# Layer-0 scale maxima for b0 and W_self0: the partition spread moved from GpSimd to a TensorE ones-matmul, with the row sums issued earlier

A Trainium2 kernel in raw Bass, reviewed for correctness before it was run.

## The reference

~~~python
import numpy as np
import jax
import jax.numpy as jnp
def _softmax(x, axis=-1):
    return jax.nn.softmax(x, axis=axis)
def _gelu(x):
    return jax.nn.gelu(x, approximate=True)
def _silu(x):
    return jax.nn.silu(x)
def _sigmoid(x):
    return jax.nn.sigmoid(x)
def _layernorm(x, axis=-1, eps=1e-05):
    m = jnp.mean(x, axis=axis, keepdims=True)
    v = jnp.var(x, axis=axis, keepdims=True)
    return (x - m) / jnp.sqrt(v + eps)
def _scatter_add(tgt, idx, src, axis=0):
    return tgt.at[idx].add(src)
def _segment_sum(src, seg, n):
    return jax.ops.segment_sum(src, seg, n)
kernel_name = 'mk_gnn_resnorm_d1_gnn_r8_fbd0d4'
def setup_inputs(seed: int=0):
    np.random.seed(seed)
    _w = jnp.asarray
    def _rec_inputs():
        import jax
        import jax.numpy as jnp
        _gk = jax.random.key(seed)
        x = -0.0002117 + 1 * jax.random.normal(jax.random.fold_in(_gk, 1), (1250, 1024), jnp.float32)
        src = jax.random.randint(jax.random.fold_in(_gk, 2), (40000,), 0, 1250, jnp.int32)
        dst = jnp.minimum((1250 * jax.random.uniform(jax.random.fold_in(_gk, 3), (40000,)) ** 2.0).astype(jnp.int32), 9999)
        _o = jnp.argsort(dst, stable=True)
        src = src[_o]
        dst = dst[_o]
        return (x, src, dst)
    x, src, dst = _rec_inputs()
    def _L0_gnn_setup():
        import jax, jax.numpy as jnp
        import numpy as np
        N_NODES = 3125
        N_EDGES = 50000
        D = 1024
        def _sage_layer(h, edge_src, edge_dst, deg_inv, W_self, W_neigh, b):
            msg = h[edge_src]
            agg = jax.ops.segment_sum(msg, edge_dst, num_segments=h.shape[0])
            mean = agg * deg_inv[:, None]
            return h @ W_self + mean @ W_neigh + b
        key = jax.random.key(seed)
        ks = jax.random.split(key, 8)
        s = 1.0 / np.sqrt(D)
        return {'x': jax.random.normal(ks[0], (N_NODES, D), dtype=jnp.float32), 'edge_src': jax.random.randint(ks[1], (N_EDGES,), 0, N_NODES, dtype=jnp.int32), 'edge_dst': jax.random.randint(ks[2], (N_EDGES,), 0, N_NODES, dtype=jnp.int32), 'W_self0': jax.random.normal(ks[3], (D, D), dtype=jnp.float32) * s, 'W_neigh0': jax.random.normal(ks[4], (D, D), dtype=jnp.float32) * s, 'b0': jnp.zeros((D,), dtype=jnp.float32), 'W_self1': jax.random.normal(ks[5], (D, D), dtype=jnp.float32) * s, 'W_neigh1': jax.random.normal(ks[6], (D, D), dtype=jnp.float32) * s, 'b1': jnp.zeros((D,), dtype=jnp.float32)}
    _L0_gnn_all = _L0_gnn_setup()
    _L0_gnn_in = {k: v for k, v in _L0_gnn_all.items() if k in ('W_self0', 'W_neigh0', 'b0', 'W_self1', 'W_neigh1', 'b1')}
    del _L0_gnn_all
    return {'x': x, 'src': src, 'dst': dst, 'L0_gnn_W_self0': _L0_gnn_in['W_self0'], 'L0_gnn_W_neigh0': _L0_gnn_in['W_neigh0'], 'L0_gnn_b0': _L0_gnn_in['b0'], 'L0_gnn_W_self1': _L0_gnn_in['W_self1'], 'L0_gnn_W_neigh1': _L0_gnn_in['W_neigh1'], 'L0_gnn_b1': _L0_gnn_in['b1']}
def reference(x, src, dst, L0_gnn_W_self0, L0_gnn_W_neigh0, L0_gnn_b0, L0_gnn_W_self1, L0_gnn_W_neigh1, L0_gnn_b1):
    import jax
    import jax.numpy as jnp
    def _L0_gnn_ref(x, edge_src, edge_dst, W_self0, W_neigh0, b0, W_self1, W_neigh1, b1):
        import jax, jax.numpy as jnp
        import numpy as np
        N_NODES = 3125
        N_EDGES = 50000
        D = 1024
        def _sage_layer(h, edge_src, edge_dst, deg_inv, W_self, W_neigh, b):
            msg = h[edge_src]
            agg = jax.ops.segment_sum(msg, edge_dst, num_segments=h.shape[0])
            mean = agg * deg_inv[:, None]
            return h @ W_self + mean @ W_neigh + b
        N = x.shape[0]
        deg = jax.ops.segment_sum(jnp.ones_like(edge_dst, dtype=x.dtype), edge_dst, num_segments=N)
        deg_inv = 1.0 / jnp.maximum(deg, 1.0)
        h = jax.nn.relu(_sage_layer(x, edge_src, edge_dst, deg_inv, W_self0, W_neigh0, b0))
        out = _sage_layer(h, edge_src, edge_dst, deg_inv, W_self1, W_neigh1, b1)
        return out
    x = _layernorm(x + _L0_gnn_ref(x, src, dst, L0_gnn_W_self0, L0_gnn_W_neigh0, L0_gnn_b0, L0_gnn_W_self1, L0_gnn_W_neigh1, L0_gnn_b1), axis=-1)
    return x
_drawn_inputs = setup_inputs
def setup_inputs(seed=0):
    import zlib
    import numpy as np
    out = dict(_drawn_inputs(seed))
    spreads = {'L0_gnn_b0': (0.0, 0.1), 'L0_gnn_b1': (0.0, 0.1)}
    factors = {}
    for name, (base, spread) in spreads.items():
        noise = np.random.default_rng([zlib.crc32(name.encode()), seed]).standard_normal(out[name].shape)
        drawn = base * np.exp(spread * noise) if base else spread * noise
        out[name] = jnp.asarray(drawn.astype(out[name].dtype))
    for name, factor in factors.items():
        out[name] = (out[name] * factor).astype(out[name].dtype)
    return out
~~~

## The kernel before

This version passed the check below.

Parts that the change does not touch are left out, as marked.

~~~python
from contextlib import ExitStack
import concourse.bass as bass
from concourse import mybir
ALU = mybir.AluOpType
ACT = mybir.ActivationFunctionType
AX = mybir.AxisListType
F32 = mybir.dt.float32
F16 = mybir.dt.float16
BF16 = mybir.dt.bfloat16
I32 = mybir.dt.int32
U16 = mybir.dt.uint16
RMAX = bass.bass_isa.ReduceOp.max
P = 128
WIN = 24
CK = 2
GR = 2
RING = 4
HOT = 8
LOT = 8
def gnn_kernel(nc, x, src, dst, Wn0, Ws0, b0, Wn1, Ws1, b1, out):
    N, D = x.shape
    E = src.shape[0]
    TP = 128
    EP = 125
    JT = -(-N // TP)
    NP = JT * TP
    LAST = N - (JT - 1) * TP
    KT = D // P
    HD = D // 2
    GE = CK * EP
    NG = E // GE
    NWIN = -(-N // WIN)
    NPAD = NP
    HN = JT * WIN
    assert TP == P and NWIN * WIN <= NPAD and D == P * KT and E == GE * NG and HD <= 512 and HN <= 512
    CH = [420, 420, N - 840]
    CO = [0, 420, 840]
    CD = [420, 420, NP - 840]
    DEG = (6, 7, 2)
    SELF = (4, 5, 3)
    BLK = JT * P
    RE = GR * GE
    NR = NG // GR
    GT = 8
    EARLY = 1
    FRONT = 7
    IT = JT // 2
    KEPT = KT - 1
    FIRST = GT * (JT - 1)
    MORE = 3 * GT
    assert FIRST + 2 * GT + (KEPT - 1) // 2 * MORE == NG
    SAME = 7
    HK = KT // 2
    ITEMS = 7
    SLOTS = 8
# ... lines 56 to 62 left out
    SUMS = {5: 0, 6: 1, 3: 2, 7: 3}
# ... lines 64 to 71 left out
    TORDER = (1, 2, 3, 7, 5, 6, 4)
    STEP7 = ((0, 1), (2, 3), (4, 5, 6), ())
    TILES_B = [t for p in range(1, IT) for t in (p, p + IT)] + [0, IT]
# ... lines 75 to 82 left out
    with ExitStack() as ctx:
        def sb(name, shape, dt):
            return ctx.enter_context(nc.sbuf_tensor(name, shape, dt))
        def sem(name):
            return ctx.enter_context(nc.semaphore(name))
# ... lines 88 to 91 left out
        A = sb("A", [P, JT, NPAD], U16)
# ... lines 93 to 107 left out
        S = sb("S", [P, 64], F32)
        nwin_i = sb("nwin_i", [1, 2], I32)
        SG = sb("SG", [P, 2, GR], F32)
# ... lines 111 to 114 left out
        ps = ctx.enter_context(nc.psum_tensor("ps", [P, 8, 512], F32))
# ... lines 116 to 120 left out
        AF = A[:].bitcast(F16)
        A32 = A[:].bitcast(I32)
        QH = HOT * CK * HN
# ... lines 124 to 127 left out
        H = [zflat[:, 2 * k * BLK:2 * (k + 1) * BLK].bitcast(F32) for k in range(KT)]
# ... lines 129 to 132 left out
        WSCUT = 4 * HK * HD
# ... lines 134 to 153 left out
        partial = nc.dram_tensor("partial", [JT, TP, D], F32).ap()
# ... lines 155 to 159 left out
        unread = xz[:, 16 * D:17 * D]
        selfb = wn[:].rearrange("p k h d -> p (k h d)").bitcast(F32)[:, 0:KEPT * N]
        b1bc = zflat[0:TP, 2 * KT * BLK:2 * KT * BLK + 2 * D].bitcast(F32)
        xres = [scratch[0:TP, 2 * i * D:2 * (i + 1) * D].bitcast(F32) for i in range(2)]
        def yrow(p, r):
            if p == 0:
                return xres[r]
            home = wnflat[0:TP] if r == 0 else wsflat[0:TP, WSCUT:]
            return home[:, 2 * p * D:2 * (p + 1) * D].bitcast(F32)
        def raw(w, k, n=1):
            return w[:, k + 1:k + 1 + n].rearrange("p k h d -> p k (h d)").bitcast(F32)
        diags = wn[:, KT].rearrange("p h d -> p (h d)").bitcast(F32)[:, 0:2 * P].rearrange("p (i c) -> p i c", i=2)
        rounded = scratch[0:TP, 0:NPAD]
        left = scratch[0:TP, NPAD:2 * NPAD]
        rest = nc.dram_tensor("rest", [TP, JT, NPAD], F16).ap()
        slices = lohot[0:TP].rearrange("p s c n -> p (s c n)")[:, 0:2 * CD[2]].rearrange("p (i n) -> p i n", i=2)
        def bank(b, n=2):
            return ps[:, b:b + n, :].rearrange("p b c -> p (b c)")
        col = {}
        def c(name, rows=P):
            i = col.setdefault(name, len(col))
            assert i < 64, name
# ... lines 182 to 259 left out
        part_out = [sem(f"part_out{i}") for i in range(2)]
        part_in = [sem(f"part_in{i}") for i in range(IT)]
        y_acc = sem("y_acc")
        rest_made = sem("rest_made")
        rest_step = sem("rest_step")
        rest_stored = sem("rest_stored")
        rest_in = [sem(f"rest_in{i}") for i in range(2)]
        rest_used = sem("rest_used")
        block = ctx.enter_context(nc.Block())
        WN = {"wn0": (wn, ws, Wn0), "ws0": (ws, ws, Ws0)}
        ORDER = ["b0", "ws0", "wn1", "ws1"]
        SPLIT = ["wn0", "ws0", "wn1", "ws1"]
        MC = {"x": 0} | {n: JT + KT * m for m, n in enumerate(SPLIT)}
        def load_weights(eng, name):
            _, buf, dram = WN[name]
            d = dram.rearrange("(k p) d -> p k d", p=P)
            for k in range(0, KT, 2):
                landed = wn0_in[k // 2] if name == "wn0" else w_in[name]
                eng.dma_start(raw(buf, k, 2), d[:, k:k + 2, :]).then_inc(landed, 16)
        def low_part(eng, name, k):
            n = SPLIT.index(name)
            eng.wait_ge(w_high, n * KT + k + 1)
            w, wr, _ = WN[name]
            eng.scalar_tensor_tensor(w[:, bass.ds(k, 1), 1, :].rearrange("p k d -> p (k d)"),
                                     wr[:, bass.ds(k + 1, 1)].rearrange("p k h d -> p (k h d)").bitcast(F32),
                                     c("s_" + name),
                                     w[:, bass.ds(k, 1), 0, :].rearrange("p k d -> p (k d)"),
                                     ALU.mult, ALU.subtract).then_inc(w_low, 1)
        UNITS, TILES = 3, 3 + 3 * KT
# ... lines 289 to 329 left out
        def _(sp):
# ... lines 331 to 337 left out
            load_weights(sp, "wn0")
            sp.dma_start(b0c[:], b0.rearrange("(f p) -> p f", p=P), allow_slow_non_contiguous=True).then_inc(b0_in, 16)
            sp.wait_ge(w_low, KT)
            load_weights(sp, "ws0")
# ... lines 342 to 374 left out
            for u in range(HK, HK + 2):
                load_raw(sp, 1, u)
            sp.wait_ge(z_low, 4 * IT)
            for n in range(2):
                load_x(n)
# ... lines 380 to 389 left out
            for r in range(2):
                sp.wait_ge(part_out[r], 16 * (IT - 1))
            for p in range(1, IT):
                for r in range(2):
                    sp.dma_start(yrow(p, r), partial[p + r * IT]).then_inc(part_in[p], 16)
            for n in range(JT):
                p, r = n // 2, n % 2
# ... lines 397 to 408 left out
            for r in range(2):
                sp.wait_ge(o_stored[r], 16 * (IT + 1))
        @block.gpsimd
        def _(pool):
# ... lines 413 to 423 left out
            pool.iota(iota_lo[:], [[1, P]], base=0, channel_multiplier=0,
                      allow_small_or_imprecise_dtypes=True).then_inc(consts_ready, 1)
            pool.iota(iota_q[:], [[1, HN]], base=0, channel_multiplier=0,
                      allow_small_or_imprecise_dtypes=True).then_inc(consts_ready, 1)
            pool.memset(A32, 0).then_inc(A_zeroed, 1)
            pool.wait_ge(table_ready, 1)
# ... lines 430 to 437 left out
            def adds(i):
# ... lines 439 to 441 left out
                for r in range(LOT):
                    add(LOT * i + r, r % RING, isinstance(i, int) and i == 0 and r == 0, bases[r])
            def low_ws0(k, step):
                v = ws[:, bass.ds(k + 1, 1)].rearrange("p k h d -> p (k h d)").bitcast(F32)
# ... lines 446 to 448 left out
                else:
                    pool.wait_ge(ws0_scaled, k + 1)
                    pool.tensor_tensor(ws[:, bass.ds(k, 1), 1, :].rearrange("p k d -> p (k d)"), v,
                                       ws[:, bass.ds(k, 1), 0, :].rearrange("p k d -> p (k d)"),
                                       ALU.subtract).then_inc(w_low, 1)
            def spread(n):
                pool.wait_ge(maxes_ready, n + 1)
                pool.partition_all_reduce(c("all" + ORDER[n]), c("max" + ORDER[n]), P, RMAX).then_inc(max_spread, 1)
            pool.wait_ge(A_zeroed, 1)
            spread(0)
            adds(0)
            adds(1)
            spread(1)
            adds(2)
            pool.wait_ge(scale_ready, 3)
            with pool.Fori(3, 6) as i:
                adds(i)
                for m in range(2):
                    low_ws0(i - 3, m)
            with pool.Fori(6, NG // LOT) as i:
                adds(i)
            with pool.If(nwin > 1):
                with pool.Fori(1, nwin) as w:
                    with pool.Fori(0, NG // RING) as i:
                        for r in range(RING):
                            add(w * NG + RING * i + r, r, False, w * (WIN // 2))
            spread(2)
            spread(3)
            pool.wait_ge(unit_ready, 3 * (KT - 1))
            for k in range(KT):
                ins = pool.memset(H[k][:, N:NP], 0.0)
            ins.then_inc(h_tail_zero, 1)
            pool.wait_ge(b1_in, 16)
            def residual(n):
                pool.wait_ge(x_again[n % 2], 16 * (n // 2 + 1))
                pool.tensor_tensor(xres[n % 2], xres[n % 2], b1bc, ALU.add).then_inc(xb_ready, 1)
            for n in range(JT):
                residual(n)
        @block.tensor
        def _(pe):
# ... lines 489 to 496 left out
            pe.matmul(ps[:, 5, 0:2 * NG], ones[0:NR, :], eb.rearrange("p a g h -> p (a g h)"), start=True,
                      stop=True).then_inc(edges_spread, 1)
            def count(s, r, slot, banks):
                pe.wait_ge(onehots_made, s + 1)
# ... lines 501 to 530 left out
            def spread_diag(m):
                pe.wait_ge(diag_ready, m + 1)
                pe.matmul(ps[:, 7, m * P:(m + 1) * P], ones[:], diags[:, m, :], start=True,
                          stop=True).then_inc(diag_spread, 1)
            for j in range(3):
                turn(j)
# ... lines 537 to 548 left out
            def panel(i, r, lhs, w, layer):
                t = 2 * i + r
                if layer == 0 and isinstance(t, int) and t < 2:
                    pe.wait_ge(panel_out, JT if t else FRONT)
                else:
                    pe.wait_ge(panel_out, (1 + layer) * JT + t - 1)
                if layer == 1 and isinstance(t, int) and t == 1:
                    pe.wait_ge(pre_ready, 3 * KT)
                s0, n = groups_of(t)
                for k in range(KT):
                    if layer == 0:
                        late = KT // 2 if isinstance(t, int) and t == 1 else 0
                        for g in range(max(k - late, 0) * n // (KT - late), max(k + 1 - late, 0) * n // (KT - late)):
                            count(s0 + g, at(s0, g, RING), at(s0, g, HOT), RING)
                        if isinstance(i, int) and t == 0:
                            pe.wait_ge(w_low, k + 1)
                    elif isinstance(i, int) and t == 0:
                        pe.wait_ge(h_low, 3 * (k + 1))
                        pe.wait_ge(w_low, 2 * KT + k + 1)
                    for a, bs in ((0, (0, 1)), (1, (0,))):
                        for b in bs:
                            for half in range(2):
                                ins = pe.matmul(ps[0:TP, 2 * r + half, :], lhs(a, k, t),
                                                w[:, k, b, half * HD:(half + 1) * HD],
                                                start=(k == 0 and a == 0 and b == 0),
                                                stop=(k == KT - 1 and a == 1))
                ins.then_inc(panel_ready, 1)
            def node_tiles(lhs, w, layer):
                for r in range(2):
                    panel(0, r, lhs, w, layer)
                with pe.Fori(1, IT - 1 + layer) as i:
                    for r in range(2):
                        panel(i, r, lhs, w, layer)
                if layer == 0:
                    for r in range(2):
                        panel(IT - 1, r, lhs, w, layer)
            pe.wait_ge(table_ready, 1)
            nwin = pe.value_load(nwin_i[0:1, 0:1], min_val=1, max_val=NWIN)
            node_tiles(lambda a, k, t: xT[a][:, k, bass.ds(t * TP, TP)], wn, 0)
            def self_part(f, n, b, counts, start, many):
                for k in range(KT):
                    for g in range(start + (KT * n + k) * many // (3 * KT), start + (KT * n + k + 1) * many // (3 * KT)):
                        count(counts + g, g % RING, g % HOT, RING)
                    if isinstance(f, int) and f == 1 and n == 0:
                        pe.wait_ge(w_low, KT + k + 1)
                    for a, h in ((0, 0), (0, 1), (1, 0)):
# ... lines 595 to 631 left out
            def neighbours(with_rest):
                for n in range(3):
                    if DEG[n] < 3:
                        pe.wait_ge(self_kept, 3 * KEPT)
                    for j in range(JT):
                        if with_rest:
                            r = slice_in(pe, n, j)
                            pe.matmul(ps[:, DEG[n], 0:CD[n]], ones16[0:TP, :], r[:, 0:CD[n]], start=(j == 0),
                                      stop=False).then_inc(rest_used, 1)
                        ins = pe.matmul(ps[:, DEG[n], 0:CD[n]], ones16[0:TP, :], AF[0:TP, j, CO[n]:CO[n] + CD[n]],
                                        start=(j == 0 and not with_rest), stop=(j == JT - 1))
# ... lines 643 to 656 left out
            def product(phase, e):
# ... lines 658 to 660 left out
                if phase == 0:
                    if m == 1 and p >= 2:
                        pe.wait_ge(z_low, 4 * (p - 1))
                    if m in (6, 3, 7):
                        pe.wait_ge(kept_ready, KEEP7.index((p, {6: 1, 3: 5, 7: 6}[m])) + 1)
                    if m == 4:
                        pe.wait_ge(c_made, MADE3.index((p, 7)) + 1)
                else:
                    if m == 1 and p >= 2:
# ... lines 670 to 677 left out
                for k in range(HK):
                    for a, bs in ((0, (0, 1)), (1, (0,))):
                        for w in bs:
                            ins = pe.matmul(ps[:, b, :], slot[:, k, a, :], Tm[m][:, k, w, :],
                                            start=(m in (1, 2, 5) and k == 0 and a == 0 and w == 0),
                                            stop=(k == HK - 1 and a == 1), skip_group_check=True)
                ins.then_inc(product_done, 1)
            for e in range(NP7):
                product(0, e)
                if e == 0:
                    pe.wait_ge(diag_ready, 3)
                    pe.matmul(ps[:, 6, 0:P], ones[:], hdiag, start=True, stop=True).then_inc(diag_spread, 1)
            def tile(n, with_rest):
                t = TILES_B[n]
                g = 6 if n % 2 == 0 else 3
                if n >= 2:
                    pe.wait_ge(y_ready, 2 * n - 2)
                elif n == 1 or with_rest:
                    pe.wait_ge(z_low, 4 * IT)
                if n == 0 and not with_rest:
                    pe.wait_ge(z_low, 4 * (IT - 1))
                if with_rest:
                    for j in range(JT):
# ... lines 701 to 708 left out
                for half, js in (((0, order[:-2]), (1, order[:-2]), (0, order[-2:]), (1, order[-2:])) if n == 0 else
                                 ((0, order), (1, order))):
                    if n == 0 and half == 0 and len(js) == 2:
                        pe.wait_ge(z_low, 4 * IT)
                    for j in js:
                        for b in range(2):
# ... lines 715 to 731 left out
        def _(act):
# ... lines 733 to 739 left out
            for j in range(JT):
                act.wait_ge(x_in[j], 16)
                act.activation(unread[0:TP], xraw[0:TP, j, :], ACT.Abs,
                               accum_out=mx[0:TP, j:j + 1]).then_inc(sums_done, 1)
                act.wait_ge(sums_done, j + 1)
            def xhigh(j):
                act.wait_ge(panel_ready, j + 1)
                act.activation(xT[0][:, :, j * TP:(j + 1) * TP],
                               bank(turned(j)).rearrange("p (k n) -> p k n", n=P)[:, :, 0:TP],
                               ACT.Copy, scale=c("s_x")).then_inc(high_ready, 1)
            act.wait_ge(scale_ready, 1)
            for j in range(FRONT + 1):
                xhigh(j)
            def split(name, k):
                n = SPLIT.index(name)
                if name != "wn0":
                    act.wait_ge(w_low, n * KT + k)
                w, wr, _ = WN[name]
                act.activation(w[:, bass.ds(k, 1), 0, :].rearrange("p k d -> p (k d)"),
                               wr[:, bass.ds(k + 1, 1)].rearrange("p k h d -> p (k h d)").bitcast(F32),
                               ACT.Copy, scale=c("s_" + name)).then_inc(w_high, 1)
            def z0out(a, t):
                return zh[0:TP, 1:KT + 1, a, bass.ds(t * P, P)]
            def row_sums(k):
                act.wait_ge(w_in["ws0"], 16 * KT // 2)
                act.activation(wn[:, KT, 0, :], raw(ws, k).rearrange("p k d -> p (k d)"), ACT.Abs,
                               accum_out=mx[:, MC["ws0"] + k:MC["ws0"] + k + 1]).then_inc(sums_done, 1)
                act.wait_ge(sums_done, JT + k + 1)
            def panels(i, layer, splits=None, sums=False):
                for r in range(2):
                    t = 2 * i + r
                    s0, n = groups_of(t)
                    for g in range(n if layer == 0 else GT):
                        if layer == 0:
                            take(s0 + g, at(s0, g, RING), RING)
                        if splits == "ws0":
                            if isinstance(t, int) and t == JT - 1:
                                if g in (1, 3, 5):
                                    split(splits, KT - 3 + g // 2)
                            elif g == 6:
                                split(splits, t - 4)
                        elif splits and g in (1, 5):
                            split(splits, 4 * i - 8 + 2 * r + g // 4)
                        if sums and g < (3 if r else 5):
                            row_sums(5 * r + g)
                    act.wait_ge(panel_ready, (1 + layer) * JT + t + 1)
                    p = bank(2 * r)[0:TP]
                    if layer == 0:
                        act.activation(z0out(0, t), p.rearrange("p (f c) -> p f c", f=KT), ACT.Copy,
                                       scale=2.0 ** -13).then_inc(high_ready, 1)
                    else:
                        act.activation(z1[0][:, bass.ds(t, 1), :].rearrange("p j d -> p (j d)"), p, ACT.Copy,
                                       scale=c("s_z1", TP)).then_inc(high_ready, 1)
            act.wait_ge(scale_ready, 2)
            for k in range(KT):
                split("wn0", k)
            for j in range(FRONT + 1, JT):
                xhigh(j)
            panels(0, 0)
            panels(1, 0, sums=True)
            act.wait_ge(scale_ready, 3)
            with act.Fori(2, 4) as i:
                panels(i, 0, "ws0")
            panels(4, 0, "ws0")
            act.wait_ge(cs_ready, 1)
            def keep(m, counts, start, many):
                for n in range(3):
                    for g in range(start + n * many // 3, start + (n + 1) * many // 3):
                        take(counts + g, g % RING, RING)
                    act.wait_ge(self_summed, 3 * m + n + 1)
                    act.activation(selfb[:, bass.ds(m * N + CO[n], CH[n])], ps[:, n, 0:CH[n]], ACT.Copy,
                                   scale=c("cs")).then_inc(self_kept, 1)
            keep(0, FIRST, 0, GT)
            with act.Fori(1, KT // 2) as v:
                for u in range(2):
                    keep(2 * v + u - 1, v * MORE + (FIRST + GT - MORE), u * MORE // 2, MORE // 2)
# ... lines 816 to 830 left out
            def t_item(phase, k, i):
# ... lines 832 to 834 left out
                if m in (7, 5, 6, 4):
                    act.wait_ge(t_sum, 4 * (HK * phase + k) + (7, 5, 6, 4).index(m) + 1)
                act.activation(Tm[m][:, k, 0, :], factor(phase, k, m), ACT.Copy,
                               scale=c(("s_wn1", "s_ws1")[phase])).then_inc(t_high, 1)
            def item(phase, e):
                p, m = ORDER7[e]
# ... lines 841 to 843 left out
                if m in SUMS:
                    act.wait_ge(sum_made, SUM7.index((phase, p, m)) + 1)
                act.activation(ring[g % SLOTS][:, :, 0, :], operand(p, m), ACT.Copy).then_inc(item_high, 1)
            def weight_sums(phase, k, dump):
                raw_landed(act, phase, k)
                m = MC[("wn1", "ws1")[phase]] + 2 * k
                for q in range(2):
                    act.activation(dump, wraw[phase][k % 2][:, q, :], ACT.Abs,
                                   accum_out=mx[:, m + q:m + q + 1]).then_inc(max_done, 1)
                    act.wait_ge(max_done, 2 * (HK * phase + k) + q + 1)
            def ws1_sums(k):
                act.wait_ge(ws1_in, 16 * (k + 1))
                for a in range(2):
                    m = MC["ws1"] + 2 * k + a
                    act.activation(ws1dump, ws1raw[:, a * HD:(a + 1) * HD], ACT.Abs,
                                   accum_out=mx[:, m:m + 1]).then_inc(ws1_summed, 1)
                    act.wait_ge(ws1_summed, 2 * k + a + 1)
            for f in range(KT):
# ... lines 862 to 875 left out
            def z_item(i):
# ... lines 877 to 880 left out
                else:
                    act.wait_ge(c_made, MADE3.index((p, m)) + 1)
                if i == 0:
                    act.wait_ge(scale_ready, 6)
                act.activation(z1[0][:, t, half], ps[:, 3 * (p % 2), :] if m == 4 else made[MADE3.index((p, m)) % 2],
                               ACT.Copy,
                               scale=c("s_z1")).then_inc(z_high, 1)
            act.wait_ge(h32_ready, 3 * KT)
            act.wait_ge(h_tail_zero, 1)
            for e in range(1, ITEMS):
                item(0, e)
            for e in range(NP7):
# ... lines 893 to 895 left out
                if m in (1, 5, 6):
                    act.wait_ge(product_done, e + 1)
                    if p:
                        act.wait_ge(c_made, MADE3.index((p - 1, {1: 2, 5: 7, 6: 3}[m])) + 1)
                    act.activation(kept[{1: 0, 5: 1, 6: 2}[m]], ps[:, 3 * (p % 2) + (2 if m == 5 else 0), :],
                                   ACT.Copy).then_inc(kept_ready, 1)
# ... lines 902 to 909 left out
            def root(n):
# ... lines 911 to 916 left out
                act.activation(ln[0:TP, r, 1:2], st[0:TP, r, 3:4], ACT.Sqrt, bias=eps[0:TP],
                               scale=1.0 / D).then_inc(std_ready, 1)
            def normalize(n):
                p, r = n // 2, n % 2
                y = yrow(p, r) if p < IT - 1 else yrow(p, r)[:, 0:HD]
                act.wait_ge(shift_ready, n + 1)
                act.activation(y, y, ACT.Identity, bias=ln[0:TP, r, 3:4],
                               scale=ln[0:TP, r, 2:3]).then_inc(o_ready[0], 1)
            for e in range(NP7):
                p, m = ORDER7[e]
# ... lines 927 to 934 left out
        def _(dve):
# ... lines 936 to 960 left out
            R = 1.5 * 2.0 ** 23
# ... lines 962 to 982 left out
            link(dve.tensor_scalar(base, base, fl[:, 6:7], None, ALU.mult))
            dve.tensor_scalar(base_i[:], basebc[0:1], 0.5, None, ALU.mult).then_inc(table_ready, 1)
            def find_q(step):
                bb = basebc[0:EP].rearrange("p (g h c) -> p h c g", h=GR, c=1).to_broadcast([EP, GR, CK, NR])
# ... lines 987 to 996 left out
            def onehots(s, r, row):
                if not (isinstance(s, int) and s < HOT):
                    dve.wait_ge(counts_ready, s - HOT + 1)
                for k in range(CK):
                    b = (r % GR) * CK + k
                    dve.tensor_scalar(lohot[0:EP, r, k, :], iota_lo[0:EP, :], lo[0:EP, b, bass.ds(row, 1)],
                                      None, ALU.is_equal)
                    ins = dve.tensor_scalar(qhot[0:EP, r, k, :], iota_q[0:EP, :], q[0:EP, b, bass.ds(row, 1)],
                                            None, ALU.is_equal)
                ins.then_inc(onehots_made, 1)
            def pow2(name, source):
                link(dve.tensor_scalar(c("t_" + name), source, 2.0 ** -40, None, ALU.max))
                link(dve.tensor_scalar(c("p_" + name).bitcast(I32), c("t_" + name).bitcast(I32), 0x7F800000, None,
                                       ALU.bitwise_and))
                link(dve.reciprocal(c("r_" + name), c("p_" + name)))
            def scale(name):
                n = ORDER.index(name)
                dve.wait_ge(max_spread, n + 1)
                pow2(name, c("all" + name))
                link(dve.tensor_scalar(c("s_" + name), c("r_" + name), 8192.0 if name == "ws0" else 4096.0, None, ALU.mult))
            def signal(s):
                dve.sem_inc(s, 1)
            def tensor_max(name, n, cols):
                dve.tensor_reduce(c("max" + name), mx[:, cols:cols + n], AX.X, ALU.max).then_inc(maxes_ready, 1)
            def xlow(j):
                dve.wait_ge(high_ready, j + 1)
                dve.scalar_tensor_tensor(xT[1][:, :, j * TP:(j + 1) * TP],
                                         bank(turned(j)).rearrange("p (k n) -> p k n", n=P)[:, :, 0:TP],
                                         c("s_x"), xT[0][:, :, j * TP:(j + 1) * TP],
                                         ALU.mult, ALU.subtract).then_inc(panel_out, 1)
            def spread_max(name, m):
                dve.wait_ge(diag_spread, m + 1)
                link(dve.tensor_reduce(c("all" + name), ps[:, 7, m * P:(m + 1) * P], AX.X, ALU.max))
            def ahead(s0, n):
                for s in range(s0, s0 + n):
                    onehots(s, s % HOT, s // GR)
            dve.wait_ge(sums_done, JT)
            link(dve.tensor_reduce(c("maxx"), mx[:, 0:JT], AX.X, ALU.max))
            dve.tensor_scalar(diags[:, 0, :], ident[:], c("maxx"), None, ALU.mult).then_inc(diag_ready, 1)
            ahead(0, EARLY)
            spread_max("x", 0)
# ... lines 1038 to 1042 left out
            dve.wait_ge(gram_ready, 1)
            dve.tensor_tensor(diags[:, 1, :], ps[:, 6, 0:P], ident[:], ALU.mult).then_inc(diag_ready, 1)
            xlow(FRONT - 1)
            spread_max("wn0", 1)
            root = c("t_wn0").bitcast(I32)
            link(dve.tensor_scalar(c("t_wn0"), c("allwn0"), 2.0 ** -80, None, ALU.max))
            link(dve.tensor_scalar(root, root, 23, None, ALU.logical_shift_right))
            link(dve.tensor_scalar(root, root, 127, None, ALU.add))
            link(dve.tensor_scalar(c("p_wn0").bitcast(I32), root, 1, 23, ALU.logical_shift_right,
                                   ALU.logical_shift_left))
            link(dve.reciprocal(c("r_wn0"), c("p_wn0")))
            link(dve.tensor_scalar(c("s_wn0"), c("r_wn0"), 8192.0, None, ALU.mult))
            signal(scale_ready)
            for k in range(KT):
                low_part(dve, "wn0", k)
            for j in range(FRONT, JT):
                xlow(j)
            dve.wait_ge(b0_in, 16)
            dve.tensor_reduce(c("maxb0"), b0c[:], AX.X, ALU.max,
                              apply_absolute_value=True).then_inc(maxes_ready, 1)
            def low(t, r):
                dve.wait_ge(high_ready, JT + t + 1)
                dve.scalar_tensor_tensor(zh[0:TP, 1:KT + 1, 1, bass.ds(t * P, P)],
                                         bank(2 * r)[0:TP].rearrange("p (f c) -> p f c", f=KT), 2.0 ** -13,
                                         zh[0:TP, 1:KT + 1, 0, bass.ds(t * P, P)],
                                         ALU.mult, ALU.subtract).then_inc(panel_out, 1)
            def z_tile(i, r, extra=None):
                t = 2 * i + r
                s0, n = groups_of(t)
                for g in range(n):
                    if not (isinstance(t, int) and s0 + g < EARLY):
                        onehots(s0 + g, at(s0, g, HOT), (s0 + g) // GR if isinstance(s0, int) else
                                t * (GT // GR) + (g - GT) // GR)
                    if g == 6:
                        low(t - 1, 1 - r)
                    if extra:
                        extra(g)
            def max_ws0(g):
                if g == 4:
                    dve.wait_ge(sums_done, JT + KT)
                    tensor_max("ws0", KT, MC["ws0"])
                if g == 7:
                    scale("ws0")
                    signal(scale_ready)
            def mul(o, a, b, f=1.0):
                link(dve.scalar_tensor_tensor(c(o), c(a), f, c(b), ALU.mult, ALU.mult))
            for t in range(4):
                z_tile(t // 2, t % 2, max_ws0 if t == 3 else None)
            with dve.Fori(2, JT // 2 - 1) as i:
                for r in range(2):
                    z_tile(i, r)
            link(dve.tensor_tensor(c("pw"), c("p_wn0"), c("p_ws0"), ALU.add))
            mul("bound", "p_x", "pw", 4.0)
            dve.wait_ge(max_spread, ORDER.index("b0") + 1)
            link(dve.tensor_tensor(c("bound"), c("bound"), c("allb0"), ALU.add))
            pow2("h", c("bound"))
            link(dve.tensor_scalar(c("s_h"), c("r_h"), 2.0 ** 13, None, ALU.mult))
            mul("cs", "p_x", "p_ws0", 2.0 ** -26)
            mul("cs", "cs", "s_h")
            signal(cs_ready)
            mul("ca", "p_x", "p_wn0", 2.0 ** -13)
            mul("ca", "ca", "s_h")
            link(dve.reciprocal(c("r_ca"), c("ca")))
            link(dve.tensor_scalar(b0h[:], b0c[:], c("s_h"), None, ALU.mult))
            z_tile(JT // 2 - 1, 0, lambda g: low_part(dve, "ws0", {1: 3, 7: 4}[g]) if g in (1, 7) else None)
            z_tile(JT // 2 - 1, 1, lambda g: low_part(dve, "ws0", g // 2 + 4) if g in (2, 4, 6) else None)
            for g in range(GT):
                onehots(FIRST + g, g, (FIRST + g) // GR)
# ... lines 1111 to 1144 left out
            for n in range(3):
                dve.wait_ge(deg_ready, n + 1)
                dve.tensor_scalar(dinvbc[:, CO[n]:CO[n] + CD[n]], ps[:, DEG[n], 0:CD[n]], 1.0, c("r_ca"),
                                  ALU.max, ALU.mult).then_inc(deg_read, 1)
            dve.wait_ge(deg_read, 3)
            def hmax(f, n):
                dve.wait_ge(h32_ready, 3 * f + n + 1)
                dve.tensor_reduce(hmx[:, 3 * f + n:3 * f + n + 1], H[f][:, CO[n]:CO[n] + CH[n]], AX.X,
                                  ALU.max).then_inc(hmax_done, 1)
            def unit(f, n):
                v = 3 * f + n
# ... lines 1156 to 1179 left out
            def s_sum(phase, e):
# ... lines 1181 to 1188 left out
                if m in (6, 3):
                    dve.wait_ge(sum_made, SUM7.index((phase, p, {6: 5, 3: 6}[m])) + 1)
                a, b, op = {5: (Hq[0][:, :, up], Hq[1][:, :, up], ALU.add),
                            6: (operand(p, 5), Hq[0][:, :, lo], ALU.subtract),
# ... lines 1193 to 1246 left out
            item_lows(0, 1)
            s_sum(0, 3)
            dve.wait_ge(hmax_done, 3 * KT)
            link(dve.tensor_reduce(c("maxh"), hmx[:], AX.X, ALU.max))
            dve.tensor_scalar(hdiag, ident[:], c("maxh"), None, ALU.mult).then_inc(diag_ready, 1)
            item_lows(0, 2)
            s_sum(0, 4)
            item_lows(0, 3)
            s_sum(0, 5)
            dve.wait_ge(diag_spread, 3)
            link(dve.tensor_reduce(c("allh"), ps[:, 6, 0:P], AX.X, ALU.max))
            pow2("hs", c("allh"))
            link(dve.tensor_scalar(c("s_z1"), c("r_hs"), 2.0 ** -9, None, ALU.mult))
            signal(scale_ready)
            for e in range(4, ITEMS):
                item_lows(0, e)
            def z_low_part(i):
                p, m = MADE7[i]
                t, half = p + (IT if m in (7, 4) else 0), slice(0, HD) if m in (2, 4) else slice(HD, D)
                dve.wait_ge(z_high, i + 1)
                dve.scalar_tensor_tensor(z1[1][:, t, half], ps[:, 3 * (p % 2), :] if m == 4 else
                                         made[MADE3.index((p, m)) % 2], c("s_z1"), z1[0][:, t, half],
                                         ALU.mult, ALU.subtract).then_inc(z_low, 1)
            for e in range(NP7):
# ... lines 1271 to 1274 left out
                if m in (2, 3, 7):
                    b = 3 * (p % 2) + {2: 1, 3: 2, 7: 0}[m]
                    dve.wait_ge(product_done, e + 1)
                    dve.wait_ge(kept_ready, KEEP7.index((p, {2: 1, 3: 6, 7: 5}[m])) + 1)
                    i = MADE3.index((p, m))
                    if i >= 2:
                        dve.wait_ge(z_low, MADE7.index(MADE3[i - 2]) + 1)
                    dve.tensor_tensor(made[i % 2], ps[:, b, :], kept[{2: 0, 3: 2, 7: 1}[m]],
                                      ALU.add).then_inc(c_made, 1)
# ... lines 1284 to 1372 left out
_INS = ["x", "src", "dst", "L0_gnn_W_neigh0", "L0_gnn_W_self0", "L0_gnn_b0", "L0_gnn_W_neigh1", "L0_gnn_W_self1",
        "L0_gnn_b1"]
def kernel(**inputs):
# ... lines 1376 to 1381 left out
    for name in _INS:
        a = _np.ascontiguousarray(inputs[name])
        arrays[f"in_{name}"] = a
        args.append(nc.dram_tensor(f"in_{name}", a.shape, _mybir.dt.from_np(a.dtype), kind="ExternalInput").ap())
    args.append(nc.dram_tensor("out_0", inputs["x"].shape, _mybir.dt.float32, kind="ExternalOutput").ap())
# ... lines 1387 to 1390 left out
~~~

## The change

The maxima of b0 and W_self0 were spread over the partitions by two `partition_all_reduce` calls, which sat in GpSimd's stream of window adds. The change puts both maxima on diagonals in a spare part of `wn`, spreads them with one ones-matmul inside node panel 3, and lets VectorE reduce the result. The W_self0 row sums move half a tile earlier so that the maxima are ready in time. The first four panels are unrolled to give the matmul a fixed place, and GpSimd keeps only the two layer-1 spreads.

~~~diff
--- before.py
+++ after.py
@@ -168,8 +168,9 @@
             return home[:, 2 * p * D:2 * (p + 1) * D].bitcast(F32)
         def raw(w, k, n=1):
             return w[:, k + 1:k + 1 + n].rearrange("p k h d -> p k (h d)").bitcast(F32)
         diags = wn[:, KT].rearrange("p h d -> p (h d)").bitcast(F32)[:, 0:2 * P].rearrange("p (i c) -> p i c", i=2)
+        wide = wn[:, KT, 1].bitcast(F32)[:, 0:2 * P]
         rounded = scratch[0:TP, 0:NPAD]
         left = scratch[0:TP, NPAD:2 * NPAD]
         rest = nc.dram_tensor("rest", [TP, JT, NPAD], F16).ap()
         slices = lohot[0:TP].rearrange("p s c n -> p (s c n)")[:, 0:2 * CD[2]].rearrange("p (i n) -> p i n", i=2)
@@ -266,9 +267,9 @@
         rest_in = [sem(f"rest_in{i}") for i in range(2)]
         rest_used = sem("rest_used")
         block = ctx.enter_context(nc.Block())
         WN = {"wn0": (wn, ws, Wn0), "ws0": (ws, ws, Ws0)}
-        ORDER = ["b0", "ws0", "wn1", "ws1"]
+        ORDER = ["wn1", "ws1"]
         SPLIT = ["wn0", "ws0", "wn1", "ws1"]
         MC = {"x": 0} | {n: JT + KT * m for m, n in enumerate(SPLIT)}
         def load_weights(eng, name):
             _, buf, dram = WN[name]
@@ -454,12 +455,10 @@
             def spread(n):
                 pool.wait_ge(maxes_ready, n + 1)
                 pool.partition_all_reduce(c("all" + ORDER[n]), c("max" + ORDER[n]), P, RMAX).then_inc(max_spread, 1)
             pool.wait_ge(A_zeroed, 1)
-            spread(0)
             adds(0)
             adds(1)
-            spread(1)
             adds(2)
             pool.wait_ge(scale_ready, 3)
             with pool.Fori(3, 6) as i:
                 adds(i)
@@ -471,10 +470,10 @@
                 with pool.Fori(1, nwin) as w:
                     with pool.Fori(0, NG // RING) as i:
                         for r in range(RING):
                             add(w * NG + RING * i + r, r, False, w * (WIN // 2))
-            spread(2)
-            spread(3)
+            spread(0)
+            spread(1)
             pool.wait_ge(unit_ready, 3 * (KT - 1))
             for k in range(KT):
                 ins = pool.memset(H[k][:, N:NP], 0.0)
             ins.then_inc(h_tail_zero, 1)
@@ -559,8 +558,12 @@
                     if layer == 0:
                         late = KT // 2 if isinstance(t, int) and t == 1 else 0
                         for g in range(max(k - late, 0) * n // (KT - late), max(k + 1 - late, 0) * n // (KT - late)):
                             count(s0 + g, at(s0, g, RING), at(s0, g, HOT), RING)
+                        if isinstance(t, int) and t == 3 and k == HK + 1:
+                            pe.wait_ge(diag_ready, 3)
+                            pe.matmul(ps[:, 7, 2 * P:4 * P], ones[:], wide, start=True, stop=True).then_inc(
+                                diag_spread, 1)
                         if isinstance(i, int) and t == 0:
                             pe.wait_ge(w_low, k + 1)
                     elif isinstance(i, int) and t == 0:
                         pe.wait_ge(h_low, 3 * (k + 1))
@@ -573,11 +576,11 @@
                                                 start=(k == 0 and a == 0 and b == 0),
                                                 stop=(k == KT - 1 and a == 1))
                 ins.then_inc(panel_ready, 1)
             def node_tiles(lhs, w, layer):
-                for r in range(2):
-                    panel(0, r, lhs, w, layer)
-                with pe.Fori(1, IT - 1 + layer) as i:
+                for t in range(4):
+                    panel(t // 2, t % 2, lhs, w, layer)
+                with pe.Fori(2, IT - 1 + layer) as i:
                     for r in range(2):
                         panel(i, r, lhs, w, layer)
                 if layer == 0:
                     for r in range(2):
@@ -684,9 +687,9 @@
                 ins.then_inc(product_done, 1)
             for e in range(NP7):
                 product(0, e)
                 if e == 0:
-                    pe.wait_ge(diag_ready, 3)
+                    pe.wait_ge(diag_ready, 4)
                     pe.matmul(ps[:, 6, 0:P], ones[:], hdiag, start=True, stop=True).then_inc(diag_spread, 1)
             def tile(n, with_rest):
                 t = TILES_B[n]
                 g = 6 if n % 2 == 0 else 3
@@ -764,9 +767,9 @@
                 act.wait_ge(w_in["ws0"], 16 * KT // 2)
                 act.activation(wn[:, KT, 0, :], raw(ws, k).rearrange("p k d -> p (k d)"), ACT.Abs,
                                accum_out=mx[:, MC["ws0"] + k:MC["ws0"] + k + 1]).then_inc(sums_done, 1)
                 act.wait_ge(sums_done, JT + k + 1)
-            def panels(i, layer, splits=None, sums=False):
+            def panels(i, layer, splits=None, sums={}):
                 for r in range(2):
                     t = 2 * i + r
                     s0, n = groups_of(t)
                     for g in range(n if layer == 0 else GT):
@@ -779,10 +782,10 @@
                             elif g == 6:
                                 split(splits, t - 4)
                         elif splits and g in (1, 5):
                             split(splits, 4 * i - 8 + 2 * r + g // 4)
-                        if sums and g < (3 if r else 5):
-                            row_sums(5 * r + g)
+                        if (r, g) in sums:
+                            row_sums(sums[r, g])
                     act.wait_ge(panel_ready, (1 + layer) * JT + t + 1)
                     p = bank(2 * r)[0:TP]
                     if layer == 0:
                         act.activation(z0out(0, t), p.rearrange("p (f c) -> p f c", f=KT), ACT.Copy,
@@ -794,10 +797,10 @@
             for k in range(KT):
                 split("wn0", k)
             for j in range(FRONT + 1, JT):
                 xhigh(j)
-            panels(0, 0)
-            panels(1, 0, sums=True)
+            panels(0, 0, sums={(1, 5): 0, (1, 6): 1, (1, 7): 2})
+            panels(1, 0, sums={(0, g): 3 + g for g in range(KT - 3)})
             act.wait_ge(scale_ready, 3)
             with act.Fori(2, 4) as i:
                 panels(i, 0, "ws0")
             panels(4, 0, "ws0")
@@ -1012,9 +1015,9 @@
             def scale(name):
                 n = ORDER.index(name)
                 dve.wait_ge(max_spread, n + 1)
                 pow2(name, c("all" + name))
-                link(dve.tensor_scalar(c("s_" + name), c("r_" + name), 8192.0 if name == "ws0" else 4096.0, None, ALU.mult))
+                link(dve.tensor_scalar(c("s_" + name), c("r_" + name), 4096.0, None, ALU.mult))
             def signal(s):
                 dve.sem_inc(s, 1)
             def tensor_max(name, n, cols):
                 dve.tensor_reduce(c("max" + name), mx[:, cols:cols + n], AX.X, ALU.max).then_inc(maxes_ready, 1)
@@ -1057,10 +1060,9 @@
                 low_part(dve, "wn0", k)
             for j in range(FRONT, JT):
                 xlow(j)
             dve.wait_ge(b0_in, 16)
-            dve.tensor_reduce(c("maxb0"), b0c[:], AX.X, ALU.max,
-                              apply_absolute_value=True).then_inc(maxes_ready, 1)
+            link(dve.tensor_reduce(c("maxb0"), b0c[:], AX.X, ALU.max, apply_absolute_value=True))
             def low(t, r):
                 dve.wait_ge(high_ready, JT + t + 1)
                 dve.scalar_tensor_tensor(zh[0:TP, 1:KT + 1, 1, bass.ds(t * P, P)],
                                          bank(2 * r)[0:TP].rearrange("p (f c) -> p f c", f=KT), 2.0 ** -13,
@@ -1079,11 +1081,17 @@
                         extra(g)
             def max_ws0(g):
                 if g == 4:
                     dve.wait_ge(sums_done, JT + KT)
-                    tensor_max("ws0", KT, MC["ws0"])
+                    link(dve.tensor_reduce(c("maxws0"), mx[:, MC["ws0"]:MC["ws0"] + KT], AX.X, ALU.max))
+                    dve.tensor_scalar(wide[:, 0:P], ident[:], c("maxb0"), None, ALU.mult)
+                    dve.tensor_scalar(wide[:, P:2 * P], ident[:], c("maxws0"), None, ALU.mult).then_inc(diag_ready, 1)
                 if g == 7:
-                    scale("ws0")
+                    dve.wait_ge(diag_spread, 3)
+                    dve.tensor_reduce(c("allb0"), ps[:, 7, 2 * P:3 * P], AX.X, ALU.max)
+                    link(dve.tensor_reduce(c("allws0"), ps[:, 7, 3 * P:4 * P], AX.X, ALU.max))
+                    pow2("ws0", c("allws0"))
+                    link(dve.tensor_scalar(c("s_ws0"), c("r_ws0"), 8192.0, None, ALU.mult))
                     signal(scale_ready)
             def mul(o, a, b, f=1.0):
                 link(dve.scalar_tensor_tensor(c(o), c(a), f, c(b), ALU.mult, ALU.mult))
             for t in range(4):
@@ -1092,9 +1100,8 @@
                 for r in range(2):
                     z_tile(i, r)
             link(dve.tensor_tensor(c("pw"), c("p_wn0"), c("p_ws0"), ALU.add))
             mul("bound", "p_x", "pw", 4.0)
-            dve.wait_ge(max_spread, ORDER.index("b0") + 1)
             link(dve.tensor_tensor(c("bound"), c("bound"), c("allb0"), ALU.add))
             pow2("h", c("bound"))
             link(dve.tensor_scalar(c("s_h"), c("r_h"), 2.0 ** 13, None, ALU.mult))
             mul("cs", "p_x", "p_ws0", 2.0 ** -26)
@@ -1252,9 +1259,9 @@
             item_lows(0, 2)
             s_sum(0, 4)
             item_lows(0, 3)
             s_sum(0, 5)
-            dve.wait_ge(diag_spread, 3)
+            dve.wait_ge(diag_spread, 4)
             link(dve.tensor_reduce(c("allh"), ps[:, 6, 0:P], AX.X, ALU.max))
             pow2("hs", c("allh"))
             link(dve.tensor_scalar(c("s_z1"), c("r_hs"), 2.0 ** -9, None, ALU.mult))
             signal(scale_ready)
~~~

## The check

The check is the build for the chip, then a run in the instruction-level simulator with its race detector on. The run must end, and the outputs must be finite and agree with the reference within bounds. The ways it can end:

A. it passes
B. a data race: two accesses to the same memory (SBUF, PSUM or DRAM) that nothing orders, a PSUM bank conflict among them
C. a semaphore race: a wait that different increments can meet, or an increment or clear that is not ordered with a wait and can change what the wait sees
D. deadlock or hang: instructions wait on each other for ever, whether the build finds the cycle, the simulator stops, or the run times out
E. NaN or inf turns up in an output or on the way
F. wrong values: finite, but they differ from the reference by more than the check allows
G. a read of memory that was never written or still holds another tile's data, or an access out of bounds
H. the build refuses the kernel: no space, an operand or instruction that the hardware rules do not allow, or a check of the builder such as low-precision accumulation
I. the chip stops the program with an error

## The review, before the run

**Semaphore counts.** `diag_ready` now goes x=1, wn0=2, wide=3, hdiag=4. PE waits for 3 before the wide matmul and for 4 before `hdiag`. `diag_spread` runs in the same order, and VectorE waits for 3 and then 4. `maxes_ready` and `max_spread` now count only wn1 and ws1. `spread(0)`, `spread(1)` and `ORDER.index` in `scale` agree with that. `scale_ready` keeps its order. Safe.

**Row sums.** The new maps give k=0..2 at t=1, g=5..7 and k=3..7 at t=2, g=0..4. That is eight in order, so `sums_done` reaches JT+KT=18. Tile 1 must hold eight groups. `low(t - 1, ...)` at g==6 and FIRST=72 support that.

**Deadlock.** VectorE makes `wide` after onehots(20), which needs count 12. PE needs it after count 21. GpSimd finishes `adds(0..2)`, groups 0 to 23, before it waits for `scale_ready` 3. The ws0 load depends only on `w_low` reaching KT. No cycle.

**The `wide` buffer.** It lies in `wn[:, KT, 1]`. The row-sum dump and `diags` lie in half 0. Both 128-column parts are written on all partitions before `diag_ready`. The later overlap with `selfb` (floats 8704 to 8750) comes after panel 3 has completed. Safe.

**Numerics.** Both maxima are non-negative, and 1.0 times one diagonal entry plus zeros gives back the same value. The 8192 factor and the `p_ws0` and `s_ws0` names are kept. Unrolling t=2 and t=3 gives the same `panel_out` thresholds.

**PSUM bank 7, the least trusted place.** Panels use banks 0 to 3 (`2 * r + half`). The RING=4 count slots therefore appear to use banks 4 to 7, with HN=240 columns each. The body of `count` is not shown. The new output `ps[:, 7, 2 * P:4 * P]` avoids columns 0:240, so the bytes are disjoint, but the bank is shared. The Trainium skill's PSUM page says that two engines on the same bank and quadrant collide even at different columns, so ordering must be by bank.

*The matmul against ACT's take.* In panel 3, s0=16 and one count is issued per k. Bank 7 gets s=19 at k=3 and s=23 at k=7. The wide matmul follows count 21 at k=5. With a four-slot ring, count 21 proves only that takes up to 17 are done.

`diag_ready` 3 reaches ACT only through row sum 7, which follows take 12. `panel_out` of JT+2 proves only the copies of panels 0 and 1. Nothing visible makes PE wait for ACT's take(19) out of bank 7 before `start=True` writes that bank. A different slot-to-bank mapping does not help, because takes 18 to 21 are all open at that point.

*VectorE's read against the next count.* At t=3, g=7, `onehots(23)` is issued before `extra(7)` reads bank 7 for `allb0` and `allws0`. count(23) waits for `onehots_made` 24, which is raised before those reads. PE may therefore write bank 7 while VectorE reads it. At g==6 the following onehots(23) would have ordered count(23) behind the reads.

Estimated timing keeps both pairs apart. About two k-steps, near 3 µs, separate count 19 from the wide matmul and the wide matmul from count 23. A check that only looks at overlap in time, or at bytes, would let this through. A happens-before check at bank level would report it. The earlier diagonal spreads through bank 7 were ordered against the counts, because VectorE read them before it made the onehots for the first count there.

**Accumulation bits.** The wide group opens and closes in one matmul, between finished count groups. Clearing bank 7's bits loses nothing, since the next count there is a new group.

**In-order completion.** The first `wide` write and the first `tensor_reduce` carry no increment of their own. `onehots` already relies on the last instruction's increment in the same way.

Chances: A 0.40, B 0.50, C 0.02, D 0.03, E 0.01, F 0.01, G 0.01, H 0.02, I 0.00.

Forecast: B.

## The result

The version failed with a data race.

~~~text
PsumBankConflict: PSUM bank conflict (core 0): Activation READ(ps) and the earlier PE WRITE(ps) both use PSUM bank 7, partitions 0-31, and nothing orders them: the earlier instruction is PE instruction #374 and engine Activation is only synchronized with PE instructions through #357. Two engines may not access one 2048-byte PSUM bank within the same 32-partition quadrant at the same time, reads included and whether or not their bytes overlap (here partitions 0-127 on PE and 0-127 on Activation): the bank is one single-ported RAM per partition and the hardware does not arbitrate. On trn2 the NEFF runs to completion and NRT reports TRAINIUM_NC_ERROR_TYPE_PSUM_COLLISION (NRT_EXEC_COMPLETED_WITH_ERR, code 1004), a colliding read can return corrupted data and a colliding Activation or DVE write is mostly dropped; measured for every pairing of a PE write, an Activation read or write and a DVE read or write in one block, clean across quadrants and across banks. Order the two with a semaphore wait, or put them on different banks. (neuron-cc's scheduler fences such pairs, in a pass concourse does not run; Tile serializes the accesses to each PSUM bank.)
Prior Instruction I-2128 :  PE Matmult wait:S[diag_ready]>=3 out=[dt.float32@ps_set+3840:[[4096, 128], [1, 256]]] in=[dt.float32@wn_set+8704:[[9216, 128], [1, 256]], dt.float32@ones_set:[[128, 128], [1, 128]]] start_tensor_calc=True stop_tensor_calc=True tile_size=(128, 128) tile_position=(0, 0)  update:S[diag_spread]++1
Current Instruction I-6894 : ACT Activation wait:S[counts_added]>=16 out=[dt.uint16@scratch_set+4560:[[5120, 128], [1, 240]]] in=[dt.float32@ps_set+3584:[[4096, 128], [1, 240]], 0, 1, 0] func=ActivationFunctionType.Copy  update:S[counts_copied]++1
~~~

## The repair

A later version passed the same check. Against the failing version:

~~~diff
--- before.py
+++ after.py
@@ -553,38 +553,40 @@
                     pe.wait_ge(panel_out, (1 + layer) * JT + t - 1)
                 if layer == 1 and isinstance(t, int) and t == 1:
                     pe.wait_ge(pre_ready, 3 * KT)
                 s0, n = groups_of(t)
                 for k in range(KT):
                     if layer == 0:
                         late = KT // 2 if isinstance(t, int) and t == 1 else 0
                         for g in range(max(k - late, 0) * n // (KT - late), max(k + 1 - late, 0) * n // (KT - late)):
                             count(s0 + g, at(s0, g, RING), at(s0, g, HOT), RING)
-                        if isinstance(t, int) and t == 3 and k == HK + 1:
+                        if isinstance(t, int) and t == 3 and k == KT - 2:
+                            pe.wait_ge(panel_out, JT + 3)
                             pe.wait_ge(diag_ready, 3)
-                            pe.matmul(ps[:, 7, 2 * P:4 * P], ones[:], wide, start=True, stop=True).then_inc(
+                            pe.matmul(ps[:, 0, 0:2 * P], ones[:], wide, start=True, stop=True).then_inc(
                                 diag_spread, 1)
                         if isinstance(i, int) and t == 0:
                             pe.wait_ge(w_low, k + 1)
                     elif isinstance(i, int) and t == 0:
                         pe.wait_ge(h_low, 3 * (k + 1))
                         pe.wait_ge(w_low, 2 * KT + k + 1)
                     for a, bs in ((0, (0, 1)), (1, (0,))):
                         for b in bs:
                             for half in range(2):
                                 ins = pe.matmul(ps[0:TP, 2 * r + half, :], lhs(a, k, t),
                                                 w[:, k, b, half * HD:(half + 1) * HD],
                                                 start=(k == 0 and a == 0 and b == 0),
                                                 stop=(k == KT - 1 and a == 1))
                 ins.then_inc(panel_ready, 1)
             def node_tiles(lhs, w, layer):
                 for t in range(4):
                     panel(t // 2, t % 2, lhs, w, layer)
+                pe.wait_ge(scale_ready, 3)
                 with pe.Fori(2, IT - 1 + layer) as i:
                     for r in range(2):
                         panel(i, r, lhs, w, layer)
                 if layer == 0:
                     for r in range(2):
                         panel(IT - 1, r, lhs, w, layer)
             pe.wait_ge(table_ready, 1)
             nwin = pe.value_load(nwin_i[0:1, 0:1], min_val=1, max_val=NWIN)
             node_tiles(lambda a, k, t: xT[a][:, k, bass.ds(t * TP, TP)], wn, 0)
@@ -1081,20 +1083,20 @@
                         extra(g)
             def max_ws0(g):
                 if g == 4:
                     dve.wait_ge(sums_done, JT + KT)
                     link(dve.tensor_reduce(c("maxws0"), mx[:, MC["ws0"]:MC["ws0"] + KT], AX.X, ALU.max))
                     dve.tensor_scalar(wide[:, 0:P], ident[:], c("maxb0"), None, ALU.mult)
                     dve.tensor_scalar(wide[:, P:2 * P], ident[:], c("maxws0"), None, ALU.mult).then_inc(diag_ready, 1)
                 if g == 7:
                     dve.wait_ge(diag_spread, 3)
-                    dve.tensor_reduce(c("allb0"), ps[:, 7, 2 * P:3 * P], AX.X, ALU.max)
-                    link(dve.tensor_reduce(c("allws0"), ps[:, 7, 3 * P:4 * P], AX.X, ALU.max))
+                    dve.tensor_reduce(c("allb0"), ps[:, 0, 0:P], AX.X, ALU.max)
+                    link(dve.tensor_reduce(c("allws0"), ps[:, 0, P:2 * P], AX.X, ALU.max))
                     pow2("ws0", c("allws0"))
                     link(dve.tensor_scalar(c("s_ws0"), c("r_ws0"), 8192.0, None, ALU.mult))
                     signal(scale_ready)
             def mul(o, a, b, f=1.0):
                 link(dve.scalar_tensor_tensor(c(o), c(a), f, c(b), ALU.mult, ALU.mult))
             for t in range(4):
                 z_tile(t // 2, t % 2, max_ws0 if t == 3 else None)
             with dve.Fori(2, JT // 2 - 1) as i:
                 for r in range(2):
~~~

## Which parts matter

Each of these was run through the same check:

- only the part of the repair at lines 562 to 564 (from `if isinstance(t, int) and t == 3 and k == HK + 1:`) of the failing version: failed with a data race ("PsumBankConflict: PSUM bank conflict (core 0): DVE READ(ps) and the earlier PE WRITE(ps) both use PSUM bank 7, partitions 0-31, and nothing orders them: the earlier instruction is PE instruction #390 and engine DVE is only synchronized with PE instructions through #382. Two engines may not access one 2048-byte PSUM bank within the same 32-partition quadrant at the same time, reads included and whether or not their bytes overlap (here partitions 0-127 on PE and 0-127 on DVE): the bank is one single-ported RAM per partition and the hardware does not arbitr")
- only the part of the repair at lines 582 to 582 (from `with pe.Fori(2, IT - 1 + layer) as i:`) of the failing version: failed with a data race, as before
- only the part of the repair at lines 1090 to 1091 (from `dve.tensor_reduce(c("allb0"), ps[:, 7, 2 * P:3 * P], AX.X, ALU.max)`) of the failing version: failed with a data race, as before
- the repair without its part at lines 562 to 564 (from `if isinstance(t, int) and t == 3 and k == HK + 1:`) of the failing version: failed with a data race, as before
- the repair without its part at lines 582 to 582 (from `with pe.Fori(2, IT - 1 + layer) as i:`) of the failing version: passed the check
- the repair without its part at lines 1090 to 1091 (from `dve.tensor_reduce(c("allb0"), ps[:, 7, 2 * P:3 * P], AX.X, ALU.max)`) of the failing version: failed with a data race ("PsumBankConflict: PSUM bank conflict (core 0): DVE READ(ps) and the earlier PE WRITE(ps) both use PSUM bank 7, partitions 0-31, and nothing orders them: the earlier instruction is PE instruction #390 and engine DVE is only synchronized with PE instructions through #382. Two engines may not access one 2048-byte PSUM bank within the same 32-partition quadrant at the same time, reads included and whether or not their bytes overlap (here partitions 0-127 on PE and 0-127 on DVE): the bank is one single-ported RAM per partition and the hardware does not arbitr")

## Why

**The fault.** The new spread of the two maxima was put in PSUM bank 7, a bank the edge counts rotate through:

`pe.matmul(ps[:, 7, 2 * P:4 * P], ones[:], wide, start=True, stop=True)`

The tool shows the matmul output at `ps_set+3840`, which is bank 7 (7 × 512 = 3584) from column 256. It shows the ACT read at `ps_set+3584`, 240 columns. The bytes are disjoint but the bank is the same.

**Which read it is.** The bodies of `count` and `take` are left out, but the numbers identify the take. In panel 3 the groups are 16 to 23, one count before each k, and each k issues six panel matmuls. Take a count as CK = 2 matmuls and leave waits unnumbered.

- If #357 ends count 19 (k = 3), six panel matmuls are #358–363.
- Count 20 is #364–365, and the panel matmuls of k = 4 are #366–371.
- Count 21 (k = HK + 1 = 5) is #372–373, and the wide matmul is #374, as the tool says.

So ACT's read is the take of count 19. Its wait `counts_added>=16` fits 19 − RING + 1.

**Why nothing orders them.** ACT waits for count 19, which comes before the wide matmul on PE. The wide matmul's own wait is for `diag_ready` 3. That chain passes through row sum 7, which ACT runs in tile 2 after take 12. With a four-slot ring, count 21 implies takes up to 17. Take 19 can therefore fall on either side of #374.

**A second race behind it.** VectorE issues `onehots(23)` before `extra(7)` reads the spread, and count 23 goes to bank 7. With only lines 562 to 564 repaired, the tool reports a DVE read of bank 7 against PE #390, with DVE synchronized through #382. The same counting makes #382 the moved wide matmul and #390 the end of count 23. In the failing version the order on both engines is the same, but the first conflict ended that run.

**What cures it.** The runs show that lines 562 to 564 and lines 1090 to 1091 are both needed, and that together they suffice. The matmul and the two reductions move to bank 0, which holds even panels and no counts.

- Before the write, bank 0 still holds panel 2. `pe.wait_ge(panel_out, JT + 3)` waits for `low(2, 0)`, which itself follows ACT's copy through `high_ready`. `diag_ready` 3 would not do, since it is raised at g == 4 and `low` runs at g == 6.
- After the reads, the next writer of bank 0 is panel 4. Its own `panel_out` threshold is also JT + 3, so that wait does not cover the reads. Count 24 precedes its first matmul and waits for one-hots that VectorE makes after the reads.

This is real ordering, not silence. It also explains why the repair passes without `pe.wait_ge(scale_ready, 3)`: that wait repeats an order already present.

**Not settled.** The three changes inside lines 562 to 564 were not run apart. By reading, the bank and the `panel_out` wait are needed. The move from k = 5 to KT − 2 looks like a matter of stalling PE less, since VectorE reaches `low(2, 0)` only after `onehots(22)` (not run).

## On a chip

Yes, if the two accesses meet in time: the Trainium skill's PSUM page says a TensorE write and a ScalarE read in one bank and quadrant raise `PSUM_COLLISION` even at disjoint columns, the run ends with status 1004, and the read can return wrong data, here wrong edge counts. How often they would meet on a chip is not shown by any run.

## The review in hindsight

The forecast was right, and so was the pair. The deciding step was to treat bank 7 as shared although columns 256 to 511 are free of counts, and then to ask which takes count 21 proves: "count 21 proves only that takes up to 17 are done." The read the tool reported is, by the counting above, the one the review named, take 19. The second pair, VectorE's reduction against count 23, was reported as soon as only the matmul was moved.

One weak point remains. The review left 0.40 on a pass and wrote "Estimated timing keeps both pairs apart", with a figure "near 3 µs". No run measured that figure, and it matters little to a checker that asks for an ordering edge. The review's own argument, that no visible wait connects take 19 to the matmul, already deserved more weight.

## What to carry to other kernels

When a small matmul is dropped into spare columns of a PSUM bank, order it against every other engine's use of that bank in the same 32-partition quadrants, not only against users of its bytes. In a ring of slots, work out which copies the latest issued producer actually proves finished; the last RING of them may still be open. Check the other end too: the reads of the result must have finished before the signal that lets the bank's next writer start.
